# A change to a kernel

A Trainium2 kernel in raw Bass. Each change is traced through the code before it is run; then its result is given, and at the end why.

## The inputs

The reference program's inputs, by name, type and shape:

~~~text
L0_attn_x: float32 [4, 1024, 128]
L0_attn_wq: float32 [128, 1024]
L0_attn_wk_down: float32 [128, 64]
L0_attn_wv_down: float32 [128, 64]
L0_attn_wk_up: float32 [32, 128]
L0_attn_wv_up: float32 [32, 128]
L0_attn_wo: float32 [1024, 128]
L0_ffn_rhs: float32 [128, 128]
L1_attn_W_KQV: float32 [384, 128]
L1_attn_W_O: float32 [128, 128]
L1_ffn_W1: float32 [512, 128]
L1_ffn_b1: float32 [512]
L1_ffn_W2: float32 [128, 512]
L1_ffn_b2: float32 [128]
~~~

## The kernel

This version passes the check below. Parts that the changes do not touch are left out, as marked.

~~~python
from contextlib import ExitStack
import numpy as np
import concourse.bass as bass
from concourse import mybir
F32 = mybir.dt.float32
BF16 = mybir.dt.bfloat16
ACT = mybir.ActivationFunctionType
ALU = mybir.AluOpType
AX = mybir.AxisListType
P = 128
B, T, D = 4, 1024, 128
TILES = T // P
HALF = TILES // 2
# ... lines 14 to 19 left out
HU = 4
UNITS = (2, H1 // HU)
WIDTH = (HU * LAT + 2 * LAT, 3 * HU * HD1)
VW = (64, 32)
VD = (LAT, HD1)
SCALE = (float(HD0) ** -0.5, float(HD1) ** -0.5)
E_STEPS = [(c, i, j) for c in range(2) for i in range(4 * c + 4) for j in range(HU)]
GROUPS = [(c, i) for c in range(2) for i in range(4 * c + 4)]
M_STEPS = [(j, t, h) for j in range(HU) for t in range(TILES) for h in range(1 + t // HALF)]
NE, NM, NG = len(E_STEPS), len(M_STEPS), len(GROUPS)
E_RING, M_RING = 2, 3
# ... lines 31 to 54 left out
VECTOR_COPIES = (("K0",), ("K0",))
PV_LAG = 6
def pv_due(s):
# ... lines 58 to 60 left out
    return behind[s] if s in behind else min(NE, s - PV_LAG + 1)
def in_unit(layer, name, u, has1, has2, prev, tail):
    if name in SLOTS_NAMES[layer]:
        kind = name[0]
        if kind in "KQR":
            return has1
        if kind == "X":
            return has2 and u == UNITS[layer] - 2
        if kind == "J":
            return has2
        return prev if kind == "G" else True
    return tail
SLOTS_NAMES = [[x for names in SLOTS[l].values() for x in names] for l in range(2)]
REDO_SECOND = ("R2", "R1")
LAST_REDO = ("R3", "R1")
TAIL_NAMES = [[x for names in TAIL[l].values() for x in names] for l in range(2)]
PE_ROUND = {"Y": 1000, "H": 900, "O": 3600}
# ... lines 78 to 84 stand in the diff
        time.append(C0 + w * (1.3 if layer == 0 else 0.9) + sum(PE_ROUND.get(x[0], C1) for x in rounds[e]))
        o = sum(700 for x in rounds[e] if x[0] in "FG") + sum(600 * (layer + 1) for x in rounds[e] if x in VECTOR_COPIES[layer])
# ... lines 87 to 92 stand in the diff
    scale = (sum(cost) + sum(other[e] for e in span)) / sum(time[e] for e in span)
    due, left, done = [], 0.0, 0
    for e in range(NE):
        if e in span:
            left += scale * time[e] - other[e]
        while done < NM and e >= M_FIRST and (e >= M_LAST or cost[done] <= left or (e >= NEG_LAST and done < NM // 2)):
            left -= cost[done]
            done += 1
# ... lines 101 to 107 stand in the diff
        self.has1, self.has2, self.prev, self.tail = has1, has2, prev, tail
        self.rounds = {}
# ... lines 110 to 117 stand in the diff
def lead_script(l):
    rounds = lambda kinds, end="": [("round", l, x + end) for k in kinds for x in SLOTS_NAMES[l] if x[0] == k]
    out = [("round", l, "X0"), ("round", l, "X1")] + rounds("J", "u0") + ([("rotate", l, 0)] if l else [])
    out += [("split", l, 0, stage) for stage in range(4)] + rounds("KQ")
    out += [("maxima", l, m, m + 4) for m in range(0, NM, 4)] + [("negmax", l, 0), ("negmax", l, 1)] + rounds("R")
    out += [("values", l)] + rounds("J", "u1") + ([("rotate", l, 1)] if l else [])
    return out + [("split", l, 1, stage) for stage in range(4)]
def close_script(l):
    out = [[("flush", l)], [("take", l)]] + [[("round", l, x)] for x in SLOTS_NAMES[l] if x[0] == "G"]
    for e in range(NE):
        out += [[("part", l, part, h)] for part, h in TAIL_PARTS[l].get(e, []) if part not in ("add", "product")]
        for x in TAIL[l].get(e, []):
            out.append([("round", l, x)])
            if x[0] in "YZFO":
# ... lines 132 to 154 stand in the diff
        self.loops = B - 1 if U > 2 else B - 2
# ... lines 156 to 165 stand in the diff
        U = UNITS[self.layer]
        for k in range(1, U + 1):
            x = Unit(self.layer, b if k < U else b + 1, k % U, 0, tail=k == U)
            x.offset = at
            at += len(x.names)
            out.append(x)
        if hasattr(self, "per_batch"):
# ... lines 173 to 180 stand in the diff
    ctx = ExitStack()
    with ctx:
        def sb(name, shape, dt=F32):
            return ctx.enter_context(nc.sbuf_tensor(name, shape, dt))
        def views(name, size, *tensors):
            whole, out = sb(name, [P, size]), []
            for offset, shape, dt in tensors:
                n = int(np.prod(shape)) // (2 if dt == BF16 else 1)
                assert offset + n <= size
# ... lines 190 to 193 left out
                out.append(v.rearrange(pattern, **dict(zip(names, shape))) if len(shape) > 1 else v)
# ... lines 195 to 230 left out
        qa0, qa1, ka, rest, q_slots, k_slots, rope, part_h, part_m = views(
# ... lines 232 to 237 left out
        KT = sb("KT", [P, 2, 4, T], BF16)
        V = [sb("V0", [P, 2, TILES, VW[0]]), sb("V1", [P, 2, TILES, HU * VW[1]])]
# ... lines 240 to 242 left out
        OT = sb("OT", [P, 2, 2, 512])
# ... lines 244 to 259 left out
        ps_st = [ctx.enter_context(nc.psum_tensor(f"ps_st{i}", [P, 512], F32)) for i in range(E_RING)]
        ps_s = [ctx.enter_context(nc.psum_tensor(f"ps_s{i}", [P, 512], F32)) for i in range(M_RING)]
        ps_acc = [ctx.enter_context(nc.psum_tensor(f"ps_acc{i}", [P, 512], F32)) for i in range(2)]
        pt = ctx.enter_context(nc.psum_tensor("pt", [P, 512], F32))
# ... lines 264 to 270 left out
        pool_chain = sem("pool_chain")
        S = []
        for l in range(2):
            S.append({n: sem(f"{n}_{l}") for n in (
                "xs_in", "xr_in", "xs_used", "xr_free", "pt_full", "pt_free", "split_done", "rope_done",
                "st_full", "st_free", "masked", "pv_done", "acc_free", "s_full", "s_free",
                "negmax_done", "v_ready", "act_ready", "stats_ready", "rstd_ready", "mid_ready", "x_ready", "out_ready", "out_done0", "out_done1",
                "chain")})
        for name in ("pt_full", "pt_free", "chain"):
# ... lines 280 to 286 stand in the diff
        out_v = out_d.rearrange("b (t p) d -> b p t d", p=P)
        def chunk_cols(c, i):
            lo = P * max(0, i - 4 * c)
            return lo, 512 - lo
        def key_cols(t, h):
            return 512 * h, min(512, P * (t + 1) - 512 * h)
        def has_diagonal(t, h):
            return h == t // HALF
# ... lines 295 to 300 left out
        def slots_out(l, name, par):
            k = int(name[1])
            if name[0] == "K":
                return KT[:, par, k, :]
# ... lines 305 to 309 left out
        def _(sp):
# ... lines 311 to 314 left out
            sp.dma_start(xs[:, :, :], x_v[0]).then_inc(S[0]["xs_in"], 16)
# ... lines 316 to 326 left out
            def load_tokens(l, b):
                sp.wait_ge(S[l]["xs_used"], b)
                if l == 1:
                    for h in range(2):
                        sp.wait_ge(S[0][f"out_done{h}"], b * 16 + 32)
                sp.dma_start(xs[:, :, :], tokens(x_v if l == 0 else mid_v, b)).then_inc(S[l]["xs_in"], 16)
            def load_residual(l, b):
                sp.wait_ge(S[l]["xr_free"], b + 1)
                sp.dma_start(xr[:, :, :], tokens(x_v if l == 0 else mid_v, b)).then_inc(S[l]["xr_in"], 16)
            def store(l, b):
                for h in range(2):
                    sp.wait_ge(S[l]["out_ready"], b * 2 + h + 1)
                    sp.dma_start(tokens(mid_v if l == 0 else out_v, b)[:, HALF * h:HALF * h + HALF, :], x2[:, h, :, :]).then_inc(S[l][f"out_done{h}"], 16)
            for l in range(2):
                load_tokens(l, 1)
                load_residual(l, 0)
                with sp.Fori(0, B - 2) as b:
# ... lines 344 to 346 left out
                load_residual(l, B - 1)
                store(l, B - 2)
                if l == 0:
                    sp.wait_ge(S[0]["xs_used"], B)
                    for h in range(2):
                        sp.wait_ge(S[0][f"out_done{h}"], 32)
                    sp.dma_start(xs[:, :, :], tokens(mid_v, 0)).then_inc(S[1]["xs_in"], 16)
                store(l, B - 1)
            for h in range(2):
# ... lines 356 to 361 stand in the diff
                if k:
                    pe.wait_ge(setup_free, k)
            pe.wait_ge(w_in, 16 * 15)
            pe.wait_ge(const_done, 1)
            setup(0)
            pe.transpose(pt[:, 0:LAT], wku[:, :], ident[0:LAT, 0:LAT])
            pe.transpose(pt[:, LAT:2 * LAT], wvu[:, :], ident[0:LAT, 0:LAT])
            pe.transpose(pt[:, 2 * LAT:2 * LAT + P], rhs[:, :], ident[:, :]).then_inc(setup_full, 1)
            for k in range(2):
                setup(1 + k)
                for h in range(4):
                    last = pe.transpose(pt[:, P * h:P * h + P], wq[:, P * (4 * k + h):P * (4 * k + h + 1)], ident[:, :])
                last.then_inc(setup_full, 1)
            setup(3)
            for h in range(H0):
                last = pe.matmul(pt[:, LAT * h:LAT * h + LAT], wqT[:, P * h:P * h + P], upT[:, 0, :], start=True, stop=True)
            last.then_inc(setup_full, 1)
            setup(4)
            for h in range(H0):
                rows = slice(LAT * (h % 4), LAT * (h % 4) + LAT)
                last = pe.matmul(pt[rows, P * (h // 4):P * (h // 4) + P], upT[:, 1, :], wo0[:, h, :], start=True, stop=True)
            last.then_inc(setup_full, 1)
# ... lines 384 to 389 left out
            for k, w in ((7, w1), (8, w2)):
                setup(k, 2)
                for c in range(4):
                    last = pe.transpose(pt[:, P * c:P * c + P], w[:, c, :], ident[:, :])
                last.then_inc(setup_full, 1)
# ... lines 395 to 399 left out
            def layer(l):
                s, plan, U = S[l], plans[l], UNITS[l]
                wp = wp0 if l == 0 else wp1
                def transfer(index, fill, banks=1):
                    pe.wait_ge(s["pt_free"], index + 2 - banks)
                    fill().then_inc(s["pt_full"], 1)
                def prep_round(index, name, b, u, n):
                    par = u % 2
                    k = int(name[1])
                    def fill():
                        if name[0] == "X":
                            for t in range(HALF):
                                last = pe.transpose(pt[:, P * t:P * t + P], xs[:, HALF * k + t, :], ident[:, :])
                            return last
                        if name[0] == "J":
                            w, tiles = WIDTH[l], (2 if l == 0 else 4)
                            for t in range(tiles):
                                at = tiles * k + t
                                last = pe.matmul(pt[:, w * t:w * t + w], xT[:, P * at:P * at + P], wp[:, u, :], start=True, stop=True)
                                if at == 0 and u == 0:
                                    last.then_inc(s["xs_used"], 1)
                            return last
                        for t in range(TILES):
# ... lines 423 to 427 left out
                            last = pe.transpose(pt_b[:, P * t:P * t + P], src, ident_b[:, :])
# ... lines 429 to 433 left out
                    if name[0] == "R" and name in ("R0", REDO_SECOND[l]):
                        pe.wait_ge(s["negmax_done"], n * 2 + (1 if name == "R0" else 2))
                    transfer(index, fill)
                def m_step(m, n, par):
                    j, t, h = M_STEPS[m]
                    k0, w = key_cols(t, h)
                    pe.wait_ge(s["s_free"], n * NM + m + 1)
# ... lines 441 to 445 left out
                def e_step(e, n, par):
# ... lines 447 to 449 left out
                    pe.wait_ge(s["st_free"], n * NE + e + 1)
                    qs = slice(512 * c + lo, 512 * c + 512)
                    ks = slice(P * i, P * i + P)
                    if l == 0:
                        pe.matmul(out, KT[:, par, 0, ks], QT[:, par, j, qs], start=True, stop=False)
                        pe.matmul(out, KT[:, par, 1, ks], QT[:, par, 4 + j, qs], start=False, stop=True).then_inc(s["st_full"], 1)
                    else:
                        pe.matmul(out, KT[:, par, j, ks], QT1[:, par, 2 + j // 2, qs], start=True, stop=True).then_inc(s["st_full"], 1)
                def pv_step(p, n, par):
# ... lines 459 to 461 left out
                    if j == 0:
                        pe.wait_ge(s["st_free"], n * NE + (E_RING + HU * (g + 1)))
# ... lines 464 to 468 left out
                        if i == 0:
                            pe.wait_ge(s["acc_free"], n * 2 + c + 1)
# ... lines 471 to 473 left out
                    last = pe.matmul(acc[rows, lo:512], v, probs[:, g % 3, j, 0:w], start=(i == 0), stop=(i == 4 * c + 3))
                    if j == HU - 1:
                        last.then_inc(s["pv_done"], 1)
                def finish(index, name, n):
                    c, k = (0 if name[0] == "F" else 1), int(name[1])
                    def fill():
                        for t in range(HALF):
                            last = pe.transpose(pt[:, P * t:P * t + P], OT[:, c, k, P * t:P * t + P], ident[:, :])
                        return last
                    pe.wait_ge(s["acc_free"], n * 2 + (c + 1 + (1 if l == 0 else 2)))
                    transfer(index, fill)
                def tail(index, name, b, n):
                    h = int(name[-1])
                    kind = name[:-2]
                    tiles = range(HALF)
                    def fill():
                        if kind in ("A0", "A1", "A"):
                            k = int(kind[1]) if l == 0 else 0
                            for t in tiles:
                                last = pe.transpose(pt[:, P * t:P * t + P], act_out[:, HALF * h + t, P * k:P * k + P], ident[:, :])
                        elif kind == "Y":
                            for t in tiles:
                                for k in range(2):
                                    last = pe.matmul(pt[:, P * t:P * t + P], aT[:, h, k, P * t:P * t + P], wvo[:, k, :], start=(k == 0), stop=(k == 1))
                        elif kind == "Z":
                            for t in tiles:
                                last = pe.matmul(pt[:, P * t:P * t + P], aT[:, h, 0, P * t:P * t + P], wo1T[:, :], start=True, stop=True)
                        elif kind == "QX":
                            for t in tiles:
                                last = pe.transpose(pt_b[:, P * t:P * t + P], qb[:, h, t, :], ident_b[:, :])
                        elif kind == "FF":
                            for t in tiles:
                                last = pe.matmul(pt[:, P * t:P * t + P], qT[:, P * t:P * t + P], qr[:, :], start=True, stop=True)
                        elif kind == "XT":
                            for t in tiles:
                                last = pe.transpose(pt[:, P * t:P * t + P], x1[:, h, t, :], ident[:, :])
                        elif kind[0] == "H":
                            last = pe.matmul(hidden_bank(name)[:, :], w1T[:, int(kind[1]), :], aT[:, h, 1, :], start=True, stop=True)
                        elif kind == "O":
                            for t in tiles:
                                for k in range(4):
                                    last = pe.matmul(pt[:, P * t:P * t + P], hT[:, h, k, P * t:P * t + P], w2T[:, k, :], start=(k == 0), stop=(k == 3))
                        return last
                    if kind in ("A0", "A") and h == 0:
                        pe.wait_ge(s["act_ready"], b * (2 * U) + 2 * U)
# ... lines 519 to 522 left out
                    if name == "H1h0":
                        pe.wait_ge(s["acc_free"], n * 2 + 3)
                    transfer(index, fill, 2 if kind[0] == "H" and name != "H0h0" else 1)
                def one_round(x, index, name):
                    if name[0] in "KQR":
                        prep_round(index, name, x.b, (x.u + 1) % U, x.n + 1)
                    elif name[0] == "X" and name != "XTh0" and name != "XTh1":
                        prep_round(index, name, x.b + 1, 0, x.n + 2)
                    elif name[0] == "J":
                        prep_round(index, name, x.b, (x.u + 2) % U, x.n + 2)
                def unit(x):
                    for e in range(NE):
                        if e == (3 if l == 0 else 2):
                            pe.wait_ge(s["pt_free"], x.base + 1)
                        e_step(e, x.n, x.par)
                        maxima = list(range(x.due[e - 1], x.due[e])) if x.has1 else []
                        for k, name in enumerate(x.rounds[e] + [None]):
                            if name is None:
                                pass
                            elif name in TAIL_NAMES[l]:
                                tail(x.at(name), name, x.b - 1, x.n)
                            elif name[0] in "FG":
                                finish(x.at(name), name, x.n - (name[0] == "G"))
                            else:
                                one_round(x, x.at(name), name)
                            share = len(maxima) if name is None else -(-len(maxima) // (len(x.rounds[e]) + 1 - k))
                            for m in maxima[:share]:
                                if m % (NM // HU) == 0 and (l == 0 or m % (NM // 2) == 0):
                                    q = f"Q{m // (NM // HU)}" if l == 0 else f"Q{m // (NM // 2)}"
                                    pe.wait_ge(s["pt_free"], x.at(q) + 2)
                                m_step(m, x.n + 1, 1 - x.par)
                            maxima = maxima[share:]
                        if x.prev:
                            for p in range(pv_due(NE + e - 1), pv_due(NE + e)):
# ... lines 557 to 562 stand in the diff
                        if name in TAIL_NAMES[l]:
                            tail(plan.close_at(name), name, B - 1, U * B - 1)
                        elif name[0] == "G":
                            finish(plan.close_at(name), name, U * B - 1)
                        elif name[0] == "J":
                            prep_round(plan.lead_at(name), name[:2], 0, int(name[3]), int(name[3]))
                        else:
                            if name == "K0" and l == 1:
                                pe.wait_ge(keys_clear, 1)
                            prep_round(plan.lead_at(name), name, 0, 0, 0)
                    elif ev[0] == "maxima":
                        if ev[2] == 0:
                            pe.wait_ge(s["pt_free"], plan.lead_at("Q3" if l == 0 else "Q1") + 2)
                        for m in range(ev[2], ev[3]):
                            m_step(m, 0, 0)
                    elif ev[0] == "flush":
# ... lines 579 to 589 stand in the diff
                        layers[l][1](x)
                for x in plans[l].end:
                    layers[l][1](x)
            for ev in SCRIPTS[2]:
# ... lines 594 to 599 stand in the diff
            def layer(l):
                s, plan, U = S[l], plans[l], UNITS[l]
                def copy_out(index, dst, src):
                    act.wait_ge(s["pt_full"], index + 1)
                    act.activation(dst, src, ACT.Copy).then_inc(s["pt_free"], 1)
                def second_keys(name, par):
                    act.activation(KT[64:128, par, 2 * int(name[1]) + 1, :], pt_b[64:128, :], ACT.Copy).then_inc(s["pt_free"], 1)
                def prep_round(index, name, b, u, n, later=False):
                    k = int(name[1])
                    par = u % 2
                    if name[0] == "X":
                        copy_out(index, xT[:, 512 * k:512 * k + 512], pt[:, :])
                    elif name[0] == "J":
# ... lines 613 to 616 left out
                        copy_out(index, qkv[:, tiles * k:tiles * k + tiles, 0:w],
                                 pt[:, 0:tiles * w].rearrange("p (t w) -> p t w", w=w))
                    elif name not in VECTOR_COPIES[l]:
                        if name[0] == "K" and l == 1:
                            act.wait_ge(s["pt_full"], index + 1)
                            act.activation(KT[0:64, par, 2 * k, :], pt_b[0:64, :], ACT.Copy)
# ... lines 623 to 626 left out
                def e_step(e, n):
# ... lines 628 to 632 left out
                    act.wait_ge(s["st_full"], n * NE + e + 1)
                    act.activation(probs[:, g % 3, j, 0:w], ps_st[e % E_RING][:, 0:w], ACT.Exp, scale=SCALE[l]).then_inc(s["st_free"], 1)
                def tail(index, name, b):
                    h, kind = int(name[-1]), name[:-2]
# ... lines 637 to 641 left out
                    elif kind == "XT":
                        copy_out(index, aT[:, h, 1, :], pt[:, :])
                    elif kind[0] == "H":
                        k = int(kind[1])
                        act.wait_ge(s["pt_full"], index + 1)
                        act.activation(hT[:, h, k, :], hidden_bank(name)[:, :], ACT.Gelu, bias=b1[:, k:k + 1]).then_inc(s["pt_free"], 1)
                def values(n, par, used):
# ... lines 649 to 656 left out
                def unit(x):
                    for e in range(NE):
                        if e == VALUES_SLOT and x.has1:
                            values(x.n + 1, 1 - x.par, x.n * NG + 3)
                        e_step(e, x.n)
                        for name in x.rounds[e - 1] if l == 1 and e else []:
                            if name[0] == "K" and name not in VECTOR_COPIES[l]:
                                second_keys(name, 1 - x.par)
                        for name in x.rounds[e]:
                            if name in TAIL_NAMES[l]:
                                tail(x.at(name), name, x.b - 1)
                            elif name[0] in "KQR":
# ... lines 669 to 674 stand in the diff
                        if name in TAIL_NAMES[l]:
                            tail(plan.close_at(name), name, B - 1)
                        elif name[0] == "J":
                            prep_round(plan.lead_at(name), name[:2], 0, int(name[3]), int(name[3]))
                        elif name[0] != "G":
                            prep_round(plan.lead_at(name), name, 0, 0, 0)
                    elif ev[0] == "values":
# ... lines 682 to 688 stand in the diff
                layers[l][1](plans[l].head)
                with act.Fori(0, plans[l].loops) as b:
                    for x in plans[l].units(b):
                        layers[l][1](x)
                for x in plans[l].end:
                    layers[l][1](x)
            for ev in SCRIPTS[2]:
# ... lines 696 to 701 stand in the diff
                ins.then_inc(pool_chain, 1)
                pool.wait_ge(pool_chain, steps[0])
            pool.memset(ident[:, :], 0.0)
            pool.memset(ident_b[:, :], 0.0)
            pool.memset(ones[:, :], 1.0)
            pool.memset(minus_half[:, :], -0.5)
            then(pool.memset(causal[:, :], 0.0))
            pool.affine_select(out=ident[:, :], in_=ident[:, :], compare_op=ALU.not_equal, fill=1.0, base=0,
                               pattern=[[-1, P]], channel_multiplier=1)
            pool.affine_select(out=ident_b[:, :], in_=ident_b[:, :], compare_op=ALU.not_equal, fill=1.0, base=0,
                               pattern=[[-1, P]], channel_multiplier=1)
            then(pool.affine_select(out=causal[:, 384:512], in_=causal[:, 384:512], compare_op=ALU.is_ge, fill=NEG,
                                    base=0, pattern=[[-1, P]], channel_multiplier=1))
# ... lines 715 to 720 left out
            for par in range(2):
                last = pool.memset(V[1][:, par, :, :].rearrange("p t (j w) -> p (t j) w", w=VW[1])[:, :, HD1:HD1 + 1], 1.0)
            last.then_inc(const_done, 1)
            def layer(l):
                s, plan, U = S[l], plans[l], UNITS[l]
                wide = WIDTH[1]
                def rotate(n, ready):
                    pool.wait_ge(s["pt_free"], ready)
                    pool.wait_ge(s["split_done"], n + 1)
                    for side in range(2):
# ... lines 731 to 736 left out
                        for e in range(2):
                            last = pool.tensor_tensor(ob[:, :, :, e], pair[:, :, :, 1 - e], sn[:, :, :, e], ALU.mult)
                    last.then_inc(s["rope_done"], 1)
# ... lines 740 to 742 left out
                def mask(e, n):
# ... lines 744 to 746 left out
                    pool.wait_ge(s["st_free"], n * NE + (E_RING + e + 1))
                    pool.sem_inc(passed_pool, 1)
                    p = probs[:, (e // HU) % 3, j, 0:P]
                    pool.affine_select(out=p, in_=p, compare_op=ALU.is_ge, fill=0.0, base=0, pattern=[[1, P]],
                                       channel_multiplier=-1).then_inc(s["masked"], 1)
                def norm(k, par):
                    pool.wait_ge(s["stats_ready"], k + 1)
                    pool.sem_inc(passed_pool, 1)
                    pool.tensor_scalar(var[:, par, :], mv[:, par, :, 1], EPS, None, ALU.add).then_inc(s["rstd_ready"], 1)
                    pool.wait_ge(s["rstd_ready"], 2 * k + 1)
                    pool.tensor_tensor(rstd[:, par, :], var[:, par, :], minus_half[:, :], ALU.pow).then_inc(s["rstd_ready"], 1)
                def unit(x):
                    for e in range(NE):
                        mask(e, x.n)
                        if l == 1 and x.has2 and e == ROTATE_SLOT:
# ... lines 762 to 779 stand in the diff
                layers[l][1](plans[l].head)
                with pool.Fori(0, plans[l].loops) as b:
                    for x in plans[l].units(b):
                        layers[l][1](x)
                for x in plans[l].end:
                    layers[l][1](x)
            for ev in SCRIPTS[2]:
# ... lines 787 to 792 stand in the diff
                ins.then_inc(chain, 1)
            def settle(chain):
                dve.wait_ge(chain, count[0])
            c = setup_chain
            dve.wait_ge(w_in, 16 * 15)
            dve.memset(mx[:, :, :, :], LOWEST)
            dve.tensor_reduce(rsc[:, 0:1], w1[:, :, :], AX.XY, ALU.add, apply_absolute_value=True)
            dve.tensor_reduce(rsc[:, 1:2], w2[:, :, :], AX.XY, ALU.add, apply_absolute_value=True).then_inc(setup_mid, 1)
# ... lines 801 to 816 left out
            for at, cc in ((0, 1), (1, 0), (2, 2)):
                dve.tensor_copy(wp1[:, :, w * at:w * at + w], pt[:, P * cc:P * cc + P].rearrange("p (g n) -> p g n", n=w))
# ... lines 819 to 857 left out
            dve.sem_inc(S[0]["pt_free"], 1)
            for l in range(2):
                s = S[l]
                dve.sem_inc(s["s_free"], M_RING)
                dve.sem_inc(s["acc_free"], 1 if l == 0 else 2)
# ... lines 863 to 867 left out
            def layer(l):
                s, plan, U = S[l], plans[l], UNITS[l]
                chain = s["chain"]
                def copy_out(index, dst, src):
                    dve.wait_ge(s["pt_full"], index + 1)
                    return dve.tensor_copy(dst, src)
                def split0(n, par, stage, ready):
# ... lines 875 to 878 left out
                    if stage == 0:
                        dve.wait_ge(s["pt_free"], ready)
# ... lines 881 to 900 left out
                def split1(n, par, stage, ready):
                    def put(slots, side, part, ats):
                        for at in ats:
                            last = dve.tensor_copy(slots[:, :, at:at + HD1], part[:, side, :, :])
# ... lines 905 to 924 left out
                def prep_round(index, name, par):
                    if name in VECTOR_COPIES[l]:
                        k = int(name[1])
                        if l == 0:
                            copy_out(index, slots_out(l, name, par), pt_b).then_inc(s["pt_free"], 1)
                        else:
                            copy_out(index, KT[0:64, par, 2 * k, :], pt_b[0:64, :])
                            dve.tensor_copy(KT[64:128, par, 2 * k + 1, :], pt_b[64:128, :]).then_inc(s["pt_free"], 1)
                def m_step(m, n):
                    j, t, h = M_STEPS[m]
                    k0, w = key_cols(t, h)
                    dve.wait_ge(s["s_full"], n * NM + m + 1)
                    dst, src = mx[:, j, t, h:h + 1], ps_s[m % M_RING][:, 0:w]
                    if has_diagonal(t, h):
                        dve.wait_ge(s["s_free"], n * NM + (m + M_RING - 1))
# ... lines 940 to 944 left out
                def negmax(n, par, half):
                    hs = slice(2 * half, 2 * half + 2)
                    dve.wait_ge(s["s_free"], n * NM + (NM // 2 * (half + 1) + M_RING))
# ... lines 948 to 957 left out
                def take_acc(c, n):
                    dve.wait_ge(s["pv_done"], n * NG + (3 + 4 + 8 * c))
                    if l == 0:
                        dve.tensor_copy(OT[:, c, 0, :], ps_acc[0][:, :])
                        dve.tensor_copy(OT[:, c, 1, :], ps_acc[1][:, :]).then_inc(s["acc_free"], 1)
                    else:
                        dve.tensor_copy(OT[:, c, 0, :], ps_acc[c][:, :]).then_inc(s["acc_free"], 1)
                def finish(index, name, u):
# ... lines 966 to 968 left out
                    dve.wait_ge(s["pt_full"], index + 1)
# ... lines 970 to 972 left out
                    base = HU * d * u + nh * d * k
# ... lines 974 to 976 left out
                    dve.sem_inc(s["pt_free"], 1)
                    if name[1] == ("1" if l == 0 else "0"):
                        dve.sem_inc(s["act_ready"], 1)
                def statistics(src, k):
                    for t in range(HALF):
                        last = dve.bn_stats(stats[:, t, :], src[:, t, :])
                    run(chain, last)
                    settle(chain)
                    for t in range(HALF):
                        last = dve.bn_aggr(mv[:, k % 2, t, :], stats[:, t, :])
                    last.then_inc(s["stats_ready"], 1)
# ... lines 988 to 993 left out
                def tail_part(part, h, b, at):
                    bc = lambda v: v.unsqueeze(2).to_broadcast([P, HALF, D])
                    y = pt[:, :].rearrange("p (t d) -> p t d", d=D)
                    if part == "add":
                        dve.wait_ge(s["xr_in"], b * 16 + 16)
                        dve.wait_ge(s["pt_full"], at(f"Yh{h}" if l == 0 else f"Zh{h}") + 1)
                        dve.tensor_tensor(r[:, h, :, :], y, xr[:, HALF * h:HALF * h + HALF, :], ALU.add).then_inc(s["pt_free"], 1)
                        dve.wait_ge(s["pt_free"], at(f"Yh{h}" if l == 0 else f"Zh{h}") + 2)
# ... lines 1002 to 1027 left out
                    elif part == "product":
                        if l == 0:
                            dve.wait_ge(s["pt_full"], at(f"FFh{h}") + 1)
                            dve.tensor_tensor(r[:, h, :, :], y, bc(sl[:, h, 1, :]), ALU.mult).then_inc(s["pt_free"], 1)
                            dve.wait_ge(s["pt_free"], at(f"FFh{h}") + 2)
# ... lines 1033 to 1036 left out
                        else:
                            dve.wait_ge(s["pt_full"], at(f"Oh{h}") + 1)
                            dve.tensor_tensor(r[:, h, :, :], y, x1b[:, h, :, :], ALU.add).then_inc(s["pt_free"], 1)
                            dve.wait_ge(s["pt_free"], at(f"Oh{h}") + 2)
# ... lines 1041 to 1045 left out
                split = split0 if l == 0 else split1
                def unit(x):
                    for e in range(NE):
                        if e == TAKE_SLOTS[0]:
                            take_acc(0, x.n)
                        if e == TAKE_SLOTS[1] and x.prev:
                            take_acc(1, x.n - 1)
                        for part, h in TAIL_PARTS[l].get(e, []) if x.tail else []:
                            tail_part(part, h, x.b - 1, x.at)
                        for name in x.rounds[e]:
                            if name in TAIL_NAMES[l]:
                                pass
                            elif name[0] in "KQR":
                                prep_round(x.at(name), name, 1 - x.par)
                            elif name[0] in "FG":
                                finish(x.at(name), name, (x.u - (name[0] == "G")) % U)
                        if x.has2 and e in SPLIT_SLOTS[l]:
                            split(x.n + 2, x.par, SPLIT_SLOTS[l].index(e), x.at("J3" if l == 0 else "J1") + 2)
                        if x.has1:
                            for m in range(x.due[e - 1], x.due[e]):
# ... lines 1066 to 1071 stand in the diff
                        if name[0] in "KQR" and name not in TAIL_NAMES[l]:
# ... lines 1073 to 1079 stand in the diff
                        run(chain, dve.memset(k_slots[:, :, 48:50], 1.0))
                        settle(chain)
                    elif ev[0] == "split":
                        split(ev[2], ev[2], ev[3], plan.lead_at(f"J{3 if l == 0 else 1}u{ev[2]}") + 2)
                    elif ev[0] == "maxima":
                        for m in range(ev[2], ev[3]):
                            m_step(m, 0)
                    elif ev[0] == "negmax":
                        negmax(0, 0, ev[2])
                    elif ev[0] == "take":
                        take_acc(1, U * B - 1)
# ... lines 1091 to 1097 stand in the diff
                layers[l][1](plans[l].head)
                settle(S[l]["chain"])
                dve.sem_clear(S[l]["chain"])
                count[0] = 0
                with dve.Fori(0, plans[l].loops) as b:
                    for x in plans[l].units(b):
                        layers[l][1](x)
                    dve.sem_inc(passed_dve, 1)
                    settle(S[l]["chain"])
                    dve.sem_clear(S[l]["chain"])
                    count[0] = 0
                for x in plans[l].end:
                    layers[l][1](x)
            for ev in SCRIPTS[2]:
                layers[ev[1]][0](ev)
# ... lines 1113 to 1121 left out
def kernel(**inputs):
# ... lines 1123 to 1126 left out
    for name in _ORDER:
        a = np.ascontiguousarray(inputs[name])
        arrays[f"in_{name}"] = a
        args.append(nc.dram_tensor(f"in_{name}", a.shape, F32, kind="ExternalInput").ap())
    for name, a in zip(("rope_cos", "rope_sin"), rope_tables()):
        arrays[name] = a
        args.append(nc.dram_tensor(name, a.shape, F32, kind="ExternalInput").ap())
    args.append(nc.dram_tensor("out", (B, T, D), F32, kind="ExternalOutput").ap())
# ... lines 1135 to 1137 left out
~~~

## The check

Each version is built for the chip and then run in the instruction-level simulator with its race detector on. The run must end, and the outputs must be finite and agree with the reference within bounds. A version can fail by a data race, a semaphore race, a deadlock, NaN or inf, wrong values, a read of memory that it has not written, or a refusal by the build. The simulator fills memory that was never written with NaN and refuses most reads of bytes that still belong to an earlier tile.

## Change 1, to the kernel above

~~~diff
--- before.py
+++ after.py
@@ -78,7 +78,7 @@
 PART = {"add": 1900, "norm": 1600, "quantise": 3000, "product": 2600, "out": 1400}
 M_FIRST, M_LAST, NEG_LAST = 3, 44, 30
 C0, C1 = 400, 900
-def spread_maxima(layer, rounds, has2, tail):
+def spread_maxima(layer, rounds, has2, tail, beside):
     time, other = [], []
     for e, (c, i, j) in enumerate(E_STEPS):
         w = 512 - P * max(0, i - 4 * c)
@@ -87,6 +87,9 @@
         o += 1300 // (layer + 1) if e in TAKE_SLOTS else 0
         o += SPLIT_COST[layer] if has2 and e in SPLIT_SLOTS[layer] else 0
         o += sum(PART[x] for x, h in TAIL_PARTS[layer].get(e, [])) if tail else 0
+        for ev in beside.get(e, []):
+            time[-1] += C1 if ev[0] == "round" else 0
+            o += PART[ev[2]] if ev[0] == "part" else 0
         other.append(o)
     cost = [170 + 1.04 * min(512, P * (t + 1) - 512 * h) for j, t, h in M_STEPS]
     span = range(M_FIRST, M_LAST + 1)
@@ -101,7 +104,7 @@
         due.append(done)
     return due
 class Unit:
-    def __init__(self, layer, b, u, base, has1=True, has2=True, prev=True, tail=False):
+    def __init__(self, layer, b, u, base, has1=True, has2=True, prev=True, tail=False, beside=None):
         self.b, self.u, self.base = b, u, base
         self.n = b * UNITS[layer] + u
         self.par = u % 2
@@ -110,8 +113,11 @@
         for e in range(NE):
             names = SLOTS[layer].get(e, []) + TAIL[layer].get(e, [])
             self.rounds[e] = [x for x in names if in_unit(layer, x, u, has1, has2, prev, tail)]
-        self.names = [x for e in range(NE) for x in self.rounds[e]]
-        self.due = spread_maxima(layer, self.rounds, has2, tail) + [0]
+        self.beside = beside or {}
+        self.names = []
+        for e in range(NE):
+            self.names += self.rounds[e] + [(ev[1], ev[2]) for ev in self.beside.get(e, []) if ev[0] == "round"]
+        self.due = spread_maxima(layer, self.rounds, has2, tail, self.beside) + [0]
         self.negmax = (self.due.index(next(d for d in self.due if d >= NM // 2)), M_LAST)
     def at(self, name):
         return self.base + self.names.index(name)
@@ -132,23 +138,35 @@
                 out[-1].append(("part", l, "add" if x[0] in "YZ" else "product", int(x[-1])))
                 out[-1].append(("norm", l, int(x[-1]) + (0 if x[0] in "YZ" else 2)))
     return out
-def bridge_script():
-    close, lead = close_script(0), lead_script(1)
-    out = close[0] + close[1] + [("clear", 1)]
-    close = close[2:]
-    while close or lead:
-        out += (close[0] if close else []) + lead[:BRIDGE_PACE]
-        close, lead = close[1:], lead[BRIDGE_PACE:]
-    return out
-BRIDGE_PACE = 1
-SCRIPTS = (lead_script(0), bridge_script(), [ev for group in close_script(1) for ev in group])
+def bridge():
+    lead, close = lead_script(1), close_script(0)
+    rest = [ev for ev in lead if ev in (("rotate", 1, 1),) or ev[:3] == ("split", 1, 1)]
+    early = {0: [("clear", 1, 0)]}
+    for e, kind, names in LEAD_SLOTS:
+        early.setdefault(e, []).extend(ev for x in names for ev in ([("split", 1, 0, k) for k in range(4)] if kind == "split" else [(kind, 1, x)]))
+    at = [e for e in LEAD_MAXIMA for k in range(2)]
+    for m, e in enumerate(at[:NM]):
+        early.setdefault(e, []).append(("maxima", 1, m, m + 1))
+    between = [("flush", 0), ("take", 0), ("clear", 1, 1)] + rest[:1] + [("round", 0, "G0"), ("round", 0, "G1")] + rest[1:]
+    late = {e: group for e, group in zip(CLOSE_SLOTS, close[4:])}
+    assert len(close[4:]) == len(CLOSE_SLOTS) and len(at) >= NM
+    return early, between, late
+LEAD_SLOTS = ((2, "round", ["X0"]), (4, "round", ["X1"]), (6, "round", ["J0u0"]), (8, "round", ["J1u0"]), (11, "rotate", [0]),
+              (15, "split", [0]), (19, "round", ["K0"]), (20, "round", ["Q0"]), (21, "round", ["K1"]), (23, "round", ["Q1"]),
+              (33, "negmax", [0]), (36, "round", ["R0"]), (38, "values", [0]), (40, "round", ["J0u1"]), (42, "round", ["J1u1"]),
+              (46, "negmax", [1]), (47, "round", ["R1"]))
+LEAD_MAXIMA = range(22, 46)
+CLOSE_SLOTS = (3, 4, 6, 7, 8, 9, 11, 13, 15, 17, 19, 21, 23, 25, 28, 30)
+EARLY, BETWEEN, LATE = bridge()
+SCRIPTS = (lead_script(0), BETWEEN, [ev for group in close_script(1) for ev in group])
 class Plan:
-    def __init__(self, layer, start):
+    def __init__(self, layer, start, before=None):
         U = UNITS[layer]
         script = [(ev[1], ev[2]) for ev in SCRIPTS[layer] if ev[0] == "round"]
-        self.lead_at = lambda name: start + script.index((layer, name))
         base = start + len(script)
-        self.head = Unit(layer, 0, 0, base, prev=False)
+        self.before = before
+        self.start, self.script = start, script
+        self.head = Unit(layer, 0, 0, base, prev=False, beside=LATE if layer == 1 else None)
         base += len(self.head.names)
         self.layer, self.first = layer, base
         self.per_batch = sum(len(x.names) for x in self.units(0))
@@ -156,10 +174,11 @@
         base += self.per_batch * self.loops
         self.end = []
         for n in range(self.loops * U + 1, B * U):
-            self.end.append(Unit(layer, n // U, n % U, base, has1=n + 1 < B * U, has2=n + 2 < B * U, tail=n % U == 0))
+            self.end.append(Unit(layer, n // U, n % U, base, has1=n + 1 < B * U, has2=n + 2 < B * U, tail=n % U == 0,
+                                 beside=EARLY if layer == 0 and n == B * U - 1 else None))
             base += len(self.end[-1].names)
         self.close = base
-        self.after = [(ev[1], ev[2]) for ev in SCRIPTS[layer + 1] if ev[0] == "round"]
+        self.next_head = None
     def units(self, b):
         out, at = [], 0
         per = 0
@@ -173,8 +192,15 @@
             for x in out:
                 x.base = b * self.per_batch + (self.first + x.offset)
         return out
+    def lead_at(self, name):
+        key = (self.layer, name)
+        if self.before and key in self.before.end[-1].names:
+            return self.before.end[-1].at(key)
+        return self.start + self.script.index(key)
     def close_at(self, name):
-        return self.close + self.after.index((self.layer, name))
+        key = (self.layer, name)
+        script = [(ev[1], ev[2]) for ev in SCRIPTS[self.layer + 1] if ev[0] == "round"]
+        return self.close + script.index(key) if key in script else self.next_head.at(key)
 def two_layers(nc, x_d, wq_d, wkd_d, wvd_d, wku_d, wvu_d, wo_d, rhs_d, wkqv_d, wo1_d, w1_d, b1_d, w2_d, b2_d,
                cos_d, sin_d, out_d):
     nc.disable_value_cache = True
@@ -280,7 +306,8 @@
             S[1][name] = S[0][name]
         keys_clear = sem("keys_clear")
         first = Plan(0, 0)
-        plans = [first, Plan(1, first.close)]
+        plans = [first, Plan(1, first.close, first)]
+        first.next_head = plans[1].head
         mid_d = nc.dram_tensor("between_layers", (B, T, D), F32, kind="Internal").ap()
         mid_v = mid_d.rearrange("b (t p) d -> b p t d", p=P)
         x_v = x_d.rearrange("b (t p) d -> b p t d", p=P)
@@ -356,6 +383,7 @@
                 sp.wait_ge(S[1][f"out_done{h}"], 16 * B + 16)
         @block.tensor
         def _(pe):
+            layers = []
             def setup(k, need=None):
                 if need is not None:
                     pe.wait_ge(setup_mid, need)
@@ -557,6 +585,8 @@
                                 pv_step(p, x.n - 1, 1 - x.par)
                         for p in range(pv_due(e - 1), pv_due(e)):
                             pv_step(p, x.n, x.par)
+                        for ev in x.beside.get(e, []):
+                            layers[ev[1]][0](ev)
                 def perform(ev):
                     if ev[0] == "round":
                         name = ev[2]
@@ -579,11 +609,13 @@
                         for p in range(pv_due(NE - 1), NE):
                             pv_step(p, U * B - 1, (U - 1) % 2)
                 return perform, unit
-            layers = [layer(0), layer(1)]
+            layers.extend([layer(0), layer(1)])
             for l in range(2):
                 for ev in SCRIPTS[l]:
                     layers[ev[1]][0](ev)
                 pe.wait_ge(S[l]["pt_free"], plans[l].lead_at(LAST_REDO[l]) + 2)
+                if l == 1:
+                    pe.wait_ge(keys_clear, 2)
                 layers[l][1](plans[l].head)
                 with pe.Fori(0, plans[l].loops) as b:
                     for x in plans[l].units(b):
@@ -594,6 +626,7 @@
                 layers[ev[1]][0](ev)
         @block.scalar
         def _(act):
+            layers = []
             for l in range(2):
                 act.sem_inc(S[l]["st_free"], E_RING)
                 act.sem_inc(S[l]["v_ready"], 1)
@@ -669,6 +702,8 @@
                                 prep_round(x.at(name), name, x.b, (x.u + 1) % U, x.n + 1, later=True)
                             elif name[0] in "XJ":
                                 prep_round(x.at(name), name, x.b, (x.u + 2) % U, x.n + 2)
+                        for ev in x.beside.get(e, []):
+                            layers[ev[1]][0](ev)
                 def perform(ev):
                     if ev[0] == "round":
                         name = ev[2]
@@ -682,7 +717,7 @@
                         act.wait_ge(s["pt_free"], plan.lead_at("J3u0" if l == 0 else "J1u0") + 2)
                         values(0, 0, None)
                 return perform, unit
-            layers = [layer(0), layer(1)]
+            layers.extend([layer(0), layer(1)])
             for l in range(2):
                 for ev in SCRIPTS[l]:
                     layers[ev[1]][0](ev)
@@ -696,6 +731,7 @@
                 layers[ev[1]][0](ev)
         @block.gpsimd
         def _(pool):
+            layers = []
             steps = [0]
             def then(ins):
                 steps[0] += 1
@@ -762,18 +798,18 @@
                             rotate(x.n + 2, x.at("J1") + 2)
                         for k in NORM_SLOTS[l].get(e, []) if x.tail else []:
                             norm((x.b - 1) * 4 + k, k % 2)
+                        for ev in x.beside.get(e, []):
+                            layers[ev[1]][0](ev)
                 def perform(ev):
                     if ev[0] == "clear":
-                        pool.wait_ge(S[0]["acc_free"], B * UNITS[0] * 2 + 1)
-                        for par in range(2):
-                            last = pool.memset(KT[:, par, :, :], 0.0)
-                        last.then_inc(keys_clear, 1)
+                        pool.wait_ge(S[0]["st_free"], (B * UNITS[0] - 1 + ev[2]) * NE + E_RING)
+                        pool.memset(KT[:, ev[2], :, :], 0.0).then_inc(keys_clear, 1)
                     elif ev[0] == "rotate":
                         rotate(ev[2], plan.lead_at(f"J1u{ev[2]}") + 2)
                     elif ev[0] == "norm":
                         norm((B - 1) * 4 + ev[2], ev[2] % 2)
                 return perform, unit
-            layers = [layer(0), layer(1)]
+            layers.extend([layer(0), layer(1)])
             for l in range(2):
                 for ev in SCRIPTS[l]:
                     layers[ev[1]][0](ev)
@@ -787,6 +823,7 @@
                 layers[ev[1]][0](ev)
         @block.vector
         def _(dve):
+            layers = []
             count = [0]
             def run(chain, ins):
                 count[0] += 1
@@ -1066,6 +1103,8 @@
                                 m_step(m, x.n + 1)
                             if e in x.negmax:
                                 negmax(x.n + 1, 1 - x.par, x.negmax.index(e))
+                        for ev in x.beside.get(e, []):
+                            layers[ev[1]][0](ev)
                 def perform(ev):
                     if ev[0] == "round":
                         name = ev[2]
@@ -1073,7 +1112,8 @@
                             prep_round(plan.lead_at(name), name, 0)
                         elif name[0] == "G":
                             finish(plan.close_at(name), name, U - 1)
-                    elif ev[0] == "clear":
+                    elif ev[0] == "clear" and ev[2] == 0:
+                        dve.wait_ge(s["pt_free"], plans[0].end[-1].base + 1)
                         dve.memset(q_slots[:, :, :, :], 0.0)
                         run(chain, dve.memset(k_slots[:, :, :], 0.0))
                         settle(chain)
@@ -1091,7 +1131,7 @@
                     elif ev[0] == "part":
                         tail_part(ev[2], ev[3], B - 1, plan.close_at)
                 return perform, unit
-            layers = [layer(0), layer(1)]
+            layers.extend([layer(0), layer(1)])
             for l in range(2):
                 for ev in SCRIPTS[l]:
                     layers[ev[1]][0](ev)
~~~

### Trace

1. Hunks in order.
   - `spread_maxima` takes `beside` and adds its cost.
   - `Unit` takes `beside`; `names` gains tuple keys, so pt indices shift.
   - `bridge_script` becomes `bridge()`, giving EARLY (beside layer 0's last unit), BETWEEN, and LATE (beside layer 1's head).
   - `Plan`: `before`, `next_head`, `lead_at` and `close_at` look in the new places.
   - PE: calls beside events; waits `keys_clear` 2 before layer 1's head.
   - ACT: calls beside events.
   - Pool: clears KT one parity at a time behind layer 0's `st_free`; calls beside events.
   - DVE: slot memsets only for `clear` 0, behind a `pt_free` wait; calls beside events.

2. Constants. E_STEPS has 4·4 + 8·4 = 48 entries, so NE = 48. M_STEPS has per j four tiles with one half and four with two, 12, times HU = 4, so NM = 48. NG = 12, M_RING = 3, E_RING = 2. Layer 0 has `loops` = 2, so `end` holds n = 5, 6, 7. EARLY goes to n = 7, where `has1` and `has2` are false.

3. Are pt indices consistent? `names` appends `self.rounds[e]` and then the beside rounds of e. PE issues them the same way, the beside loop being last in each e. `lead_at` finds `(1, "X0")` in `before.end[-1].names`. `close_at` finds `(0, "G0")` and `(0, "G1")` in BETWEEN and the other layer 0 close rounds in the head. `plans` is built before `first.next_head` is set, and `close_at` is called only afterwards. The numbering closes.

4. Is KT cleared while still read? Pool waits `S[0]["st_free"]` at `(B * UNITS[0] - 1 + ev[2]) * NE + E_RING`. For parity 0 that is 7·48 + 2 = 338: the initial 2 plus all 336 exps of units 0 to 6. Unit 7 reads parity 1, so KT[:, 0] is free. For parity 1 it is 386, all eight units. PE waits `keys_clear` 1 before layer 1's K0 and 2 before the head. The second increment needs every E step of unit 7, including those PE issues after K0's wait at slot 19, so neither wait can be met by the wrong increment. This closes at `pe.wait_ge(keys_clear, 2)`.

5. Do the DVE memsets of `q_slots` and `k_slots` overtake layer 0's transposes from the shared views? They wait `pt_free` at `plans[0].end[-1].base + 1`. A transfer at an index waits `index + 1`, so this value means that every round below unit 7's base is drained, including R3 of n = 7 in unit 6. This closes; the view offsets are left out.

6. Can the head overwrite layer 0's PSUM early? `st_free` and `acc_free` of layer 1 start with credits, so its first waits pass at once. PE, however, runs the flush first, whose last group waits layer 0's `st_free` at n·48 + 2 + 48, all exps. G0 then waits `acc_free` at 14 + 3 = 17, the final take. Matmuls complete in program order, as the Trainium skill's TensorE page states, so layer 1's first `st_full` follows the flushed reads of `probs`. This closes for ps_st, ps_acc and probs.

7. EARLY's event order needs a hand run. `bridge()` first appends every LEAD_SLOTS event, then the maxima:
   `at = [e for e in LEAD_MAXIMA for k in range(2)]` over `range(22, 46)`. Thus m = 0, 1 are at slot 22, m = 2, 3 at 23, and generally m = 2(e − 22) and the next one. Slot 32 has 20 and 21; slot 33 has 22 and 23; slot 45 has 46 and 47. All 48 fit, and the assert on `len(at)` holds.

8. LEAD_SLOTS has `(33, "negmax", [0])`. Because that loop runs first, `early[33]` is `[("negmax", 1, 0), ("maxima", 1, 22, 23), ("maxima", 1, 23, 24)]`. Is the negmax satisfiable ahead of the two maxima that share its slot?
   The DVE's negmax has `dve.wait_ge(s["s_free"], n * NM + (NM // 2 * (half + 1) + M_RING))`. With n = 0 and half = 0 the threshold is 24 + 3 = 27.

9. What is `S[1]["s_free"]` then? It begins with `dve.sem_inc(s["s_free"], M_RING)`, that is 3. The m_step's own increment stands in left-out lines, but its rate is fixed by the printed waits: PE waits `n * NM + m + 1` with a ring of three, and the next unit's threshold grows by exactly NM for its 48 steps. One increment per step fits both, and the negmax threshold is therefore exactly the 24 steps of the first half plus the initial credit.
   By slot 33 DVE has performed m = 0 to 21, from slots 22 to 32, eleven slots of two. The value can reach at most 3 + 22 = 25. The wait needs 27.

10. Could another engine supply the missing two? They belong to m = 22 and 23, whose PSUM operand is reduced into `mx` by DVE's m_step. PE only writes `ps_s` and signals `s_full`. Pool cannot access PSUM, by the Trainium skill's PSUM page, and no printed ACT line touches `s_free`. On DVE both m_steps come after the negmax in the same list, and `for ev in x.beside.get(e, []): layers[ev[1]][0](ev)` emits that list in order. DVE executes its stream in order, so its wait stands ahead of its only remedy.

11. Do the older paths share this order? In `unit`, `m_step` is emitted for `range(x.due[e - 1], x.due[e])` before `if e in x.negmax`, so the steps of that slot come first. In `lead_script` all the maxima precede both negmax events. Only the new merged list reverses them. The second negmax, at slot 46, needs 48 + 3 = 51 and follows slot 45's last maxima, so it would have closed.

12. The consequence elsewhere: PE can issue m = 22 to 24, whose waits are at 23 to 25, but m = 25 needs 26 and stops. Layer 1's R0 at slot 36 also waits `negmax_done`, which never comes. ACT and Pool run out of `st_full` and `st_free` progress soon after. Nothing frees DVE.

13. Does anything fail before slot 33? X0 at slot 2 takes mid batch 0, which SP loads after storing batch 2 from unit 6's tail. That store does not depend on unit 7. J0u0 at slot 6 follows X1 through pt. Rotate 0 at slot 11 waits for J1u0's drain, and J1u0 is issued at slot 8. Split 0 at 15 precedes K0 at 19. Q1 at slot 23 needs a check: maxima m = 0 is at slot 22 and PE waits there for `plan.lead_at("Q3" if l == 0 else "Q1") + 2`.

14. That wait is on the pt round of Q1, which PE itself issues at slot 23. At slot 22 `early[22]` is only the two maxima, since K1 is at 21 and Q1 at 23. PE's `("maxima", 1, 0, 1)` has `ev[2] == 0`, so it waits for `pt_free` at index(Q1) + 2, meaning that Q1 has been filled and drained. PE has not issued Q1's transposes, and the wait is ahead of them in its own in-order stream. Rounds up to K1 drain `pt_free` to at most index(Q1) + 1: index(K1) + 2 equals index(Q1) + 1 if Q1 follows directly, and layer 0's own F rounds between them would leave the count below Q1's need just the same. This is a second self-wait, met earlier than step 8's.

15. Weighing. The first stop is PE at slot 22 of layer 0's last unit, waiting for the drain of Q1, which it issues at slot 23. Behind it, DVE would stop at slot 33 on 27 against 25. Both are certain on every schedule and rest on printed slot tables. The KT, PSUM and slot-memset orders closed, and no earlier race was found. The forecast is a hang.

Verdict before the run: it deadlocks (chance of passing: 3 in 100).

### Result

The version deadlocked.

~~~text
DeadlockException: Deadlock detected!
simulate(): machine quiescent with 7 timeline(s) still parked — deadlock:
  Core 0: PE waits for ACT, ACT waits for PE.
  The program has branches, so an instruction said to be still to come may never run.
  Core 0: PE is stuck at I-5368 (EventSemaphore, just before kernel.py:473): pt_free_0 (Sem115) is 186 and must be >= 187. ACT I-14798 (Activation, kernel.py:637) would add 1, but comes 1 instruction after I-14796, where ACT is stuck; 122 more instructions would add to it.
  Core 0: ACT is stuck at I-14796 (Activation, kernel.py:667): st_full_0 (Sem118) is 359 and must be >= 360. PE I-5374 (Matmult, kernel.py:483) would add 1, but comes 4 instructions after I-5368, where PE is stuck; 24 more instructions would add to it.
  Core 0: DVE is stuck at I-24660 (EventSemaphore, just before kernel.py:978): s_full_1 (Sem149) is 0 and must be >= 1. PE I-5369 (Matmult, kernel.py:473) would add 1, but comes 1 instruction after I-5368, where PE is stuck; 383 more instructions would add to it.
  Core 0: PL is stuck at I-19256 (EventSemaphore, just before kernel.py:786): st_free_0 (Sem119) is 361 and must be >= 371. ACT I-14796 (Activation, kernel.py:667) would add 1, but ACT is stuck at it; 24 more instructions would add to it.
  Core 0: SP is stuck at I-132 (DMACopy, kernel.py:366): out_ready_0 (Sem132) is 6 and must be >= 7. DVE I-25097 (TensorTensor, kernel.py:1030) would add 1, but comes 298 instructions after I-24660, where DVE is stuck; 1 more instruction would add to it.
~~~

## Trying a fix

Step 14 found it. PE holds at pt_free_0 186 against 187, the drain of Q1 before m = 0 in slot 22; ACT's drain follows the exp at st_full_0 360, slot 23. Q1 must enter slot 22, and step 8's negmax must follow slot 33's maxima.

~~~diff
--- before.py
+++ after.py
@@ -153,6 +153,6 @@
     return early, between, late
 LEAD_SLOTS = ((2, "round", ["X0"]), (4, "round", ["X1"]), (6, "round", ["J0u0"]), (8, "round", ["J1u0"]), (11, "rotate", [0]),
-              (15, "split", [0]), (19, "round", ["K0"]), (20, "round", ["Q0"]), (21, "round", ["K1"]), (23, "round", ["Q1"]),
-              (33, "negmax", [0]), (36, "round", ["R0"]), (38, "values", [0]), (40, "round", ["J0u1"]), (42, "round", ["J1u1"]),
+              (15, "split", [0]), (19, "round", ["K0"]), (20, "round", ["Q0"]), (21, "round", ["K1"]), (22, "round", ["Q1"]),
+              (34, "negmax", [0]), (36, "round", ["R0"]), (38, "values", [0]), (40, "round", ["J0u1"]), (42, "round", ["J1u1"]),
               (46, "negmax", [1]), (47, "round", ["R1"]))
 LEAD_MAXIMA = range(22, 46)
~~~

Q1 now precedes m = 0 within slot 22, and ACT can drain it after exp 22, which PE has issued. At slot 34 the negmax finds 3 + 24 = 27 and still precedes R0 at 36. The main risk is hidden: layer 1's later X rounds may need a load that SP issues only after layer 0's last store, or a shared view may be overwritten early. Those slots and views are left out. Chance of passing: 66 in 100.

The patched version passed the check.

The run confirms that both self-waits are gone and that the left-out X slots and shared views, the forecast's open risks, stop nothing; it was not run on a chip. The patch cures the fault and keeps the overlap: Q1 moves one slot earlier, right behind K1's slot, and the first negmax one slot later. "Q1 must enter slot 22" is too strong: a per-half wait in PE's `perform`, as in `unit`, is another place. Neither of the two moves was tested alone.

## Why change 1 failed

The rule comes from the code: an engine's in-order stream may not wait for an event whose supply depends on an instruction later in that same stream. Before the change `lead_script` put all K and Q rounds before the maxima and all maxima before both negmax events, while layer 1's `unit` waited for each half's own Q.

A chip would hang too. The Trainium skill's TensorE page lets only LDWEIGHTS be pulled ahead of matmuls, so nothing would issue Q1 past the wait.

The trace in hindsight. The forecast was right, and step 14 decided it. Steps 8 to 11 found a second, latent fault, which the failing run did not reach, since DVE stopped at maximum 0. Step 12 and the part of step 15 that has DVE stop at slot 33 are therefore false for this version: PE never issues m = 0, so DVE waits for it at slot 22. They would hold only with Q1's order mended and the negmax left at slot 33. Step 9 inferred the increment per m_step from printed waits because the incrementing lines are left out. The patched version does not have that fault: at slot 34 the 24 steps of the first half precede negmax, giving 27, and its run ended. Step 5 left the view offsets open; the patched version passed without a race reported there.

To carry over. When a serial script is spread over slots, trace each wait back through the instructions that supply it, across engines, and check that none of them comes after the wait in the waiting engine's own stream. Another engine may supply the event at a later slot, as long as it can get there without the waiting engine. A wait that covered the whole lead, such as the one on Q1, needs its last round ahead of the first consumer, by moving either of them, or a split by consumer.
